# A change to a kernel

A Trainium2 kernel in Tile for eight cores. Each change is traced through the code before it is run; then its result is given, and at the end why.

## The inputs

From the reference program:

~~~python
kernel_name = 'mk_adaln_d1_jaxref_r8_a552fe'
~~~

The reference program's inputs, by name, type and shape, before any split over the cores:

~~~text
L0_attn_x: bfloat16 [2, 1024, 128]
L0_attn_w_dw: bfloat16 [128, 3]
L0_attn_w_pw: bfloat16 [128, 128]
L0_attn_w_qkv: bfloat16 [384, 128]
L0_attn_w_o: bfloat16 [128, 128]
L0_attn_w_gate: bfloat16 [128, 128]
L0_attn_b_gate: bfloat16 [128]
L0_attn_ln_g: bfloat16 [128]
L0_attn_ln_b: bfloat16 [128]
L0_attn_w_moe_gate: bfloat16 [4, 128]
L0_attn_w1: bfloat16 [4, 512, 128]
L0_attn_b1: bfloat16 [4, 512]
L0_attn_w2: bfloat16 [4, 128, 512]
L0_attn_b2: bfloat16 [4, 128]
L0_ffn_wg: bfloat16 [128, 8]
L0_ffn_w_gate: bfloat16 [8, 128, 512]
L0_ffn_w_down: bfloat16 [8, 512, 128]
L0_c: bfloat16 [2, 128]
L0_wmod: bfloat16 [128, 768]
~~~

## The kernel

This version passes the check below.

~~~python
import numpy as np
import concourse.bass as bass
from concourse import mybir
ACT = mybir.ActivationFunctionType
ALU = mybir.AluOpType
AX = mybir.AxisListType
BF = mybir.dt.bfloat16
F32 = mybir.dt.float32
def input_shard_spec():
    return {
        "L0_attn_x": ("core_a", None, None),
        "L0_c": ("core_a", None),
    }
def bc(ap, axis, n):
    shape = list(ap.shape)
    assert shape[axis] == 1
    shape[axis] = n
    return ap.broadcast_to(shape)
def _const_tables():
    import ml_dtypes
    ident = np.eye(128, dtype=np.float32)
    p = np.arange(128)
    s = p % 64
    cmask = (s[:, None] <= np.arange(64)[None, :]).astype(np.float32)
    ltri = (p[:, None] < p[None, :]).astype(np.float32)
    bd = (p[:, None] // 8 == np.arange(16)[None, :]).astype(np.float32)
    m4 = (((p % 32) // 8)[:, None] == np.arange(4)[None, :]).astype(np.float32)
    ca = np.concatenate([ident, cmask, bd, m4], axis=1).astype(ml_dtypes.bfloat16)
    ind = np.zeros((4, 2, 2, 128), np.float32)
    for e in range(4):
        ind[e, e // 2, e % 2, :] = 1.0
    ind = ind.reshape(4, 512).astype(ml_dtypes.bfloat16)
    inv = 1.0 / 10000.0 ** (np.arange(0, 8, 2, dtype=np.float32) / 8)
    th = np.arange(1024, dtype=np.float32)[:, None] * inv[None, :]
    cos = np.cos(th).astype(np.float32)
    sin = np.sin(th).astype(np.float32)
    fi = (p % 8) // 2
    rope = np.zeros((4, 128, 2, 256), np.float32)
    for q in range(4):
        rope[q, :, 0, :] = cos[q * 256:(q + 1) * 256].T[fi]
        rope[q, :, 1, :] = sin[q * 256:(q + 1) * 256].T[fi]
    pc = np.zeros((8, 128, 52), np.float32)
    for c in range(8):
        for r in range(8):
            pc[c, :, r] = float(r // 4 == c // 4 and r < c)
            pc[c, :, 8 + r] = float(r < c)
        pc[c, :, 16] = float(c % 4 != 0)
        pc[c, :, 17] = float(c % 4 == 0)
        tab = np.zeros((128, 2, 2, 4, 2), np.float32)
        for n in range(2):
            t = (c % 4) * 256 + n * 128 + p
            tab[:, n, 0] = cos[t][:, :, None]
            tab[:, n, 1] = sin[t][:, :, None]
        pc[c, :, 20:52] = tab.reshape(128, 32)
    return ca, ltri.astype(ml_dtypes.bfloat16), ind, rope, pc
def kernel(tc, ins, outs):
    nc = tc.nc
    V, S, G, PE, SP = nc.vector, nc.scalar, nc.gpsimd, nc.tensor, nc.sync
    out = outs[0]
    RG = [list(range(8))]
    ca_np, lt_np, ind_np, rope_np, pc_np = _const_tables()
    ca_d = nc.inline_tensor(ca_np, name="ca_tab")
    lt_d = nc.inline_tensor(lt_np, name="lt_tab")
    ind_d = nc.inline_tensor(ind_np, name="ind_tab")
    rope_d = nc.inline_tensor(rope_np, name="rope_tab")
    pc_d = nc.inline_tensor(pc_np, name="pc_tab")
    x_d = ins["L0_attn_x"]
    pid = SP.partition_id()
    q = pid % 4
    with tc.sbuf_pool(name="sb", bufs=1) as sb, tc.psum_pool(name="ps", bufs=1) as ps, tc.manual_schedule():
        cnt = [0]
        def T(shape, dt=BF, name=None, bufs=1, tag=None):
            cnt[0] += 1
            return sb.tile(shape, dt, name=name or f"t{cnt[0]}", tag=tag or name or f"t{cnt[0]}", bufs=bufs)
        def SM(name, dt=F32):
            return ps.tile([128, 512 if dt == F32 else 1024], dt, name=name, tag="sm", bufs=4)
        def BIG(name, n=1024, dt=F32):
            return ps.tile([128, n], dt, name=name, tag="big", bufs=2)
        epst = T([128, 1], F32, "epst")
        V.memset(epst[:], 1e-5)
        xt = T([128, 2, 128], BF, "xt")
        SP.dma_start(out=xt[:], in_=x_d[0, bass.ds(q * 256, 256), :].rearrange("(n p) d -> p n d", p=128))
        xh = T([3, 128], BF, "xh")
        SP.dma_start(out=xh[:], in_=x_d[0, bass.ds((q * 256 + 1021) % 1024, 3), :])
        pc = T([128, 52], F32, "pct")
        SP.dma_start(out=pc[:], in_=pc_d[bass.ds(pid, 1), :, :].rearrange("o p f -> (o p) f"))
        ropek = pc[:, 20:52].rearrange("p (n c f) -> p n c f", n=2, c=2)
        rope = T([128, 2, 256], F32, "rope")
        SP.dma_start(out=rope[:], in_=rope_d[bass.ds(q, 1), :, :, :].rearrange("o p a t -> (o p) a t"))
        ccol = T([128, 1], BF, "ccol")
        S.dma_start(out=ccol[:], in_=ins["L0_c"][:, :].rearrange("o d -> d o"))
        wmod = T([128, 768], BF, "wmod")
        S.dma_start(out=wmod[:, 0:256], in_=ins["L0_wmod"][:, 0:256])
        cb = T([128, 212], BF, "cb")
        S.dma_start(out=cb[:], in_=ca_d[:, :])
        ident = cb[:, 0:128]
        cmask = cb[:, 128:192]
        bdm = cb[:, 192:208]
        wdw = T([128, 3], BF, "wdw")
        S.dma_start(out=wdw[:], in_=ins["L0_attn_w_dw"][:, :])
        wpw = T([128, 128], BF, "wpw")
        G.dma_start(out=wpw[:], in_=ins["L0_attn_w_pw"][:, :])
        wqkv = T([128, 3, 128], BF, "wqkv")
        G.dma_start(out=wqkv[:], in_=ins["L0_attn_w_qkv"][:, :].rearrange("(j p) d -> p j d", p=128))
        wog = T([128, 2, 128], BF, "wog")
        G.dma_start(out=wog[:, 1, :], in_=ins["L0_attn_w_gate"][:, :])
        G.dma_start(out=wog[:, 0, :], in_=ins["L0_attn_w_o"][:, :])
        G.dma_start(out=wmod[:, 256:768], in_=ins["L0_wmod"][:, 256:768])
        bz = T([128, 640], BF, "bz")
        V.memset(bz[:], 0.0)
        b1s = T([128, 512], BF, "b1s")
        V.memset(b1s[:], 0.0)
        ind = T([128, 512], BF, "ind")
        V.memset(ind[:], 0.0)
        nhalf = T([128, 2], F32, "nhalf")
        V.memset(nhalf[:], -0.5)
        ones = T([128, 128], BF, "ones")
        V.memset(ones[:], 1.0)
        vaug = T([128, 2, 16, 9], BF, "vaug")
        V.memset(vaug[:], 1.0)
        dmy = T([128, 1], F32, "dmy")
        S.activation(dmy[:], epst[:], ACT.Exp)
        SP.dma_start(out=bz[0:1, 0:128], in_=ins["L0_attn_b_gate"][:].unsqueeze(0))
        SP.dma_start(out=bz[0:1, 128:640], in_=ins["L0_attn_b2"][:, :].rearrange("e d -> (e d)").unsqueeze(0))
        SP.dma_start(out=b1s[0:4, :], in_=ins["L0_attn_b1"][:, :])
        SP.dma_start(out=ind[0:4, :], in_=ind_d[:, :])
        gbc = T([128, 2], BF, "gbc")
        SP.dma_start(out=gbc[:, 0:1], in_=ins["L0_attn_ln_g"][:].unsqueeze(1))
        SP.dma_start(out=gbc[:, 1:2], in_=ins["L0_attn_ln_b"][:].unsqueeze(1))
        wmg = T([128, 4], BF, "wmg")
        SP.dma_start(out=wmg[:], in_=ins["L0_attn_w_moe_gate"][:, :].rearrange("e d -> d e"), allow_slow_non_contiguous=True)
        wgr = T([128, 8], BF, "wgr")
        SP.dma_start(out=wgr[:], in_=ins["L0_ffn_wg"][:, :])
        ltri = T([128, 128], BF, "ltri")
        SP.dma_start(out=ltri[:], in_=lt_d[:, :])
        def fill(t_, k, n=212):
            for _ in range(k):
                PE.matmul(t_[:, 0:n], ident, cb[:, 0:n], start=True, stop=True)
        st1 = T([128, 3, 6], F32, "st1")
        mv1 = T([128, 3, 2], F32, "mv1")
        ve1 = T([128, 3], F32, "ve1")
        rs1 = T([128, 3], F32, "rs1")
        for n in range(2):
            V.bn_stats(st1[:, n, :], xt[:, n, :])
        for n in range(2):
            V.bn_aggr(mv1[:, n, :], st1[:, n, :])
        V.tensor_scalar(ve1[:, 0:2], mv1[:, 0:2, 1], 1e-5, None, ALU.add)
        G.tensor_tensor(rs1[:, 0:2], ve1[:, 0:2], nhalf[:], ALU.pow)
        V.bn_stats(st1[0:3, 2, :], xh[:])
        V.bn_aggr(mv1[0:3, 2, :], st1[0:3, 2, :])
        V.tensor_scalar(ve1[0:3, 2:3], mv1[0:3, 2, 1:2], 1e-5, None, ALU.add)
        G.tensor_tensor(rs1[0:3, 2:3], ve1[0:3, 2:3], nhalf[0:3, 0:1], ALU.pow)
        w1 = T([128, 4, 4, 128], BF, "w1")
        G.dma_start(out=w1[:], in_=ins["L0_attn_w1"][:, :, :].rearrange("e (p j) d -> p e j d", j=4))
        w2 = T([128, 4, 512], BF, "w2")
        G.dma_start(out=w2[:], in_=ins["L0_attn_w2"][:, :, :].rearrange("e d f -> d e f"))
        wdwf = T([128, 3], F32, "wdwf")
        V.tensor_copy(wdwf[:], wdw[:])
        cex = T([128, 1], F32, "cex")
        S.activation(cex[:], ccol[:], ACT.Tanh, scale=0.5)
        tp0 = SM("tp0", BF)
        tp = SM("tpw", BF)
        wsrc = [wpw[:], wqkv[:, 0, :], wqkv[:, 1, :], wqkv[:, 2, :], wog[:, 1, :], wog[:, 0, :]]
        def wtp(i):
            PE.transpose((tp if i else tp0)[:, i * 128:(i + 1) * 128], wsrc[i], ident)
        wtp(0)
        V.tensor_scalar(cex[:], cex[:], 0.5, 0.5, ALU.mult, ALU.add)
        sc = T([128, 1], BF, "sc")
        V.tensor_tensor(sc[:], cex[:], ccol[:], ALU.mult)
        scb = T([128, 128], BF, "scb")
        V.tensor_copy(scb[:], bc(sc[:], 1, 128))
        mcp = SM("mcp")
        fill(mcp, 10)
        for j in (0, 1):
            PE.matmul(mcp[:, j:j + 1], wmod[:, j * 128:(j + 1) * 128], sc[:], start=True, stop=True)
        for i in range(1, 6):
            wtp(i)
        mrow = SM("mrow")
        PE.matmul(mrow[:, 0:256], scb[:], wmod[:, 0:256], start=True, stop=True)
        for i, j in enumerate((3, 4, 2, 5)):
            PE.matmul(mrow[:, 256 + i:257 + i], wmod[:, j * 128:(j + 1) * 128], sc[:], start=True, stop=True)
        xn = T([128, 2, 128], BF, "xn")
        for n in range(2):
            V.tensor_scalar(xn[:, n, :], xt[:, n, :], mv1[:, n, 0:1], rs1[:, n:n + 1], ALU.subtract, ALU.mult)
        modc = T([128, 4], F32, "modc")
        V.tensor_copy(modc[:, 0:1], mcp[:, 0:1])
        V.tensor_scalar(modc[:, 1:2], mcp[:, 1:2], 1.0, None, ALU.add)
        xnh = T([3, 128], BF, "xnh")
        V.tensor_scalar(xnh[:], xh[:], mv1[0:3, 2, 0:1], rs1[0:3, 2:3], ALU.subtract, ALU.mult)
        modh = T([128, 2], F32, "modh")
        V.tensor_scalar(modh[:], modc[:, 0:2], pc[:, 16:17], None, ALU.mult)
        pwk = T([128, 3, 128], BF, "pwk")
        for k in range(3):
            S.activation(pwk[:, k, :], tp0[:, 0:128], ACT.Copy, scale=wdwf[:, k:k + 1])
        WR = T([128, 6, 128], BF, "WR")
        qk = tp[:, 128:384].rearrange("p (a e) -> p a e", a=2)
        rotv = WR[:, 0:4, :].rearrange("p (a b) (e two) -> p a b e two", b=2, two=2)
        S.copy(WR[:, 0:4, :].rearrange("p (a b) e -> p a b e", b=2)[:, :, 0, :], qk)
        qk2 = qk.rearrange("p a (e two) -> p a e two", two=2)
        S.activation(rotv[:, :, 1, :, 0], qk2[:, :, :, 1], ACT.Copy, scale=-1.0)
        S.copy(rotv[:, :, 1, :, 1], qk2[:, :, :, 0])
        S.copy(WR[:, 4:6, :], tp[:, 384:640].rearrange("p (a e) -> p a e", a=2))
        rows = T([128, 2, 128], F32, "rows")
        S.copy(rows[:], mrow[:, 0:256].rearrange("p (a x) -> p a x", a=2))
        id32 = T([128, 128], F32, "id32")
        G.tensor_copy(id32[:], ident)
        ones32 = T([128, 128], F32, "ones32")
        G.memset(ones32[:], 1.0)
        tx = SM("tx", BF)
        for n in range(2):
            PE.transpose(tx[:, 128 * n:128 * n + 128], xn[:, n, :], ident)
        txh = SM("txh", BF)
        PE.transpose(txh[:, 0:3], xnh[:], ident[0:3, 0:3])
        hT = T([128, 260], BF, "hT")
        h32 = T([128, 260], F32, "h32")
        V.tensor_scalar(hT[:, 3:259], tx[:, 0:256], modc[:, 1:2], modc[:, 0:1], ALU.mult, ALU.add)
        V.tensor_scalar(hT[:, 0:3], txh[:, 0:3], modh[:, 1:2], modh[:, 0:1], ALU.mult, ALU.add)
        S.activation(h32[:, 3:259], tx[:, 0:256], ACT.Identity, scale=modc[:, 1:2], bias=modc[:, 0:1])
        V.tensor_scalar(h32[:, 0:3], txh[:, 0:3], modh[:, 1:2], modh[:, 0:1], ALU.mult, ALU.add)
        wgn = T([128, 128], BF, "wgn")
        S.activation(wgn[:], tp[:, 512:640], ACT.Copy, scale=-1.0)
        wo = T([128, 128], BF, "wo")
        S.activation(wo[:], tp[:, 640:768], ACT.Copy, scale=0.5)
        x1p = SM("x1p")
        for k in range(3):
            PE.matmul(x1p[:, 0:257], pwk[:, k, :], hT[:, k:k + 257], start=(k == 0), stop=(k == 2))
        V.tensor_copy(modc[:, 2:3], mrow[:, 256:257])
        V.tensor_scalar(modc[:, 3:4], mrow[:, 257:258], 1.0, None, ALU.add)
        gcs = T([128, 2], F32, "gcs")
        V.tensor_copy(gcs[:], mrow[:, 258:260])
        gca = T([128, 2], F32, "gca")
        V.scalar_tensor_tensor(gca[:], gcs[:], -1.0, gcs[:], ALU.mult, ALU.max)
        V.tensor_scalar(gcs[:], gcs[:], 0.0, 2.0, ALU.is_ge, ALU.mult)
        V.tensor_scalar(gca[:], gca[:], 0.25, None, ALU.max)
        V.scalar_tensor_tensor(gcs[:], gcs[:], -1.0, gca[:], ALU.add, ALU.mult)
        m4 = T([128, 4], F32, "m4")
        V.tensor_copy(m4[:], cb[:, 208:212])
        x1T = T([128, 258], BF, "x1T")
        V.tensor_tensor(x1T[:, 0:257], x1p[:, 0:257], h32[:, 2:259], ALU.add)
        V.scalar_tensor_tensor(x1T[:, 0:1], x1T[:, 1:2], pc[:, 17:18], x1T[:, 0:1], ALU.mult, ALU.add)
        kp = BIG("kp", 512)
        qp = BIG("qp", 512)
        vp = SM("vp")
        fill(kp, 3)
        xs = [x1T[:, 1 + 128 * n:129 + 128 * n] for n in range(2)]
        for n in range(2):
            PE.matmul(kp[:, n * 256:n * 256 + 256], xs[n], WR[:, 2:4, :].rearrange("p a e -> p (a e)"), start=True, stop=True)
        for n in range(2):
            PE.matmul(vp[:, n * 128:n * 128 + 128], xs[n], WR[:, 4, :], start=True, stop=True)
        for a in range(2):
            PE.matmul(qp[:, a * 256:256 + a * 256], WR[:, a, :], x1T[:, 1:257], start=True, stop=True)
        nmr = T([128, 2], F32, "nmr")
        G.tensor_tensor(nmr[:], mv1[:, 0:2, 0], rs1[:, 0:2], ALU.mult)
        G.tensor_scalar(nmr[:], nmr[:], -1.0, None, ALU.mult)
        htok = T([128, 2, 128], F32, "htok")
        for n in range(2):
            G.tensor_scalar(htok[:, n, :], xt[:, n, :], rs1[:, n:n + 1], nmr[:, n:n + 1], ALU.mult, ALU.add)
        G.tensor_scalar(rows[:, 1, :], rows[:, 1, :], 1.0, None, ALU.add)
        G.tensor_tensor(htok[:], htok[:], bc(rows[:, 1:2, :], 1, 2), ALU.mult)
        G.tensor_tensor(htok[:], htok[:], bc(rows[:, 0:1, :], 1, 2), ALU.add)
        xp = SM("xp")
        for n in range(2):
            for k in range(3):
                PE.matmul(xp[:, n * 128:128 + n * 128], hT[:, 128 * n + 1 + k:128 * n + 129 + k], pwk[:, k, :],
                          start=(n == 0 and k == 0), stop=False, skip_group_check=True)
        dg = T([128, 2, 128], F32, "dg")
        for i in range(2):
            S.activation(dg[:, i, :], ident, ACT.Copy, scale=gcs[:, i:i + 1])
        grp = SM("grp")
        PE.matmul(grp[:, 0:256], ones32[:], dg[:].rearrange("p a e -> p (a e)"), start=True, stop=True)
        x1t = T([128, 2, 128], F32, "x1t")
        kv_ = kp[:, 0:512].rearrange("p (n x) -> p n x", n=2)
        rab = T([128, 2, 2, 128], BF, "rab")
        for c in range(2):
            V.tensor_tensor(rab[:, c].rearrange("p n (h f) -> p n h f", f=8), kv_[:, :, c * 128:(c + 1) * 128].rearrange("p n (h f) -> p n h f", f=8),
                            bc(ropek[:, :, c, :].unsqueeze(2), 2, 16), ALU.mult)
        kr = T([128, 2, 128], BF, "kr")
        V.tensor_tensor(kr[:], rab[:, 0], rab[:, 1], ALU.add)
        ke = T([128, 2, 128], BF, "ke")
        S.copy(vaug[:, :, :, 0:8], vp[:, 0:256].rearrange("p (n h m) -> p n h m", n=2, m=8))
        S.activation(ke[:], kr[:], ACT.Exp)
        kl = T([128, 2, 128], BF, "kl")
        V.tensor_scalar(kl[:], kr[:], 0.0, None, ALU.max)
        ktok = T([128, 2, 128], BF, "ktok")
        V.scalar_tensor_tensor(ktok[:], ke[:], 1.0, kl[:], ALU.min, ALU.add)
        va = [vaug[:, n, :, :].rearrange("p h m -> p (h m)") for n in range(2)]
        stp = SM("stp")
        for n in range(2):
            PE.matmul(stp[:, 0:144], ktok[:, n, :], va[n], start=(n == 0), stop=(n == 1))
        tk = SM("tk", BF)
        for n in range(2):
            PE.transpose(tk[:, n * 128:(n + 1) * 128], ktok[:, n, :], ident)
        s3p = BIG("s3p", 512)
        PE.matmul(s3p[:, 0:144], ktok[:, 0, :], va[0], start=True, stop=True)
        for n in range(2):
            PE.matmul(s3p[:, 144 + n * 144:288 + n * 144], ktok[0:64, n, :], vaug[0:64, n, :, :].rearrange("p h m -> p (h m)"), start=True, stop=True)
        for n in range(2):
            PE.matmul(xp[:, n * 128:128 + n * 128], id32[:], htok[:, n, :], start=False, stop=True, skip_group_check=True)
        gab = T([128, 2, 128], F32, "gab")
        S.copy(gab[:], grp[:, 0:256].rearrange("p (a e) -> p a e", a=2))
        kT = T([128, 256], BF, "kT")
        S.copy(kT[:], tk[:, 0:256])
        gp = BIG("gp", 512)
        for n in range(2):
            o = gp[:, n * 128:128 + n * 128]
            PE.matmul(o, xs[n], WR[:, 5, :], start=True, stop=False)
            PE.matmul(o, x1T[:, 128 * n:128 + 128 * n], wgn[:], start=False, stop=False)
            PE.matmul(o, ones[:], bz[:, 0:128], start=False, stop=True)
        w1T = T([128, 16, 128], BF, "w1T")
        w2T = T([128, 16, 128], BF, "w2T")
        w2v = w2[:].rearrange("d e (p j) -> d e j p", j=4)
        def wtr(get, hh, t_):
            for i in range(8):
                PE.transpose(t_[:, i * 128:(i + 1) * 128], get(2 * hh + i // 4, i % 4), ident)
        def wev(dst, hh, t_):
            S.copy(dst[:, 8 * hh:8 * hh + 8, :], t_[:].rearrange("p (a e) -> p a e", a=8))
        qab = T([128, 2, 256], BF, "qab")
        V.tensor_tensor(qab[:], qp[:, 0:512].rearrange("p (a t) -> p a t", a=2), rope[:], ALU.mult)
        stm = T([128, 16, 9], F32, "stm")
        V.tensor_tensor(stm[:], stp[:, 0:144].rearrange("p (h m) -> p h m", h=16), bc(bdm.unsqueeze(2), 2, 9), ALU.mult)
        qr = T([128, 256], BF, "qr")
        V.tensor_tensor(qr[:], qab[:, 0], qab[:, 1], ALU.add)
        loc = T([128, 9], F32, "loc")
        V.tensor_reduce(loc[:], stm[:].rearrange("p h m -> p m h"), AX.X, ALU.add)
        ev = T([128, 8, 9], F32, "ev")
        with tc.collective(replica_groups=RG, shared_outs=[ev[:]], sems=1) as cc:
            (r,) = cc.sems
            inc = cc.remote_dma_broadcast_einops(ev[:], loc[:], remote_sem=r, repeat="R p f -> S p R f")
            cc.wait_inc(r, inc, acquire=[ev[:]])
        fup = T([128, 8, 512], BF, "fup")
        fdn = T([128, 8, 4, 128], BF, "fdn")
        V.memset(fdn[0:1, 0, 0, 0:1], 0.0)
        V.memset(fdn[0:1, 4, 0, 0:1], 0.0)
        V.memset(fup[0:1, 0, 0:1], 0.0)
        V.memset(fup[0:1, 4, 0:1], 0.0)
        for hh in range(2):
            SP.dma_start(out=fdn[:, 4 * hh:4 * hh + 4], in_=ins["L0_ffn_w_down"][4 * hh:4 * hh + 4, :, :].rearrange("e (p j) d -> p e j d", j=4))
        for hh in range(2):
            SP.dma_start(out=fup[:, 4 * hh:4 * hh + 4], in_=ins["L0_ffn_w_gate"][4 * hh:4 * hh + 4, :, :].rearrange("e d f -> d e f"))
        gbf = T([128, 2], F32, "gbf")
        G.tensor_copy(gbf[:], gbc[:])
        pmk = T([128, 8, 128], BF, "pmk")
        qx = T([128, 256], BF, "qx")
        S.activation(qx[:], qr[:], ACT.Exp)
        s3c = T([128, 432], BF, "s3c")
        S.copy(s3c[:], s3p[:, 0:432])
        s3 = T([128, 3, 144], BF, "pst")
        G.tensor_tensor(s3[:].rearrange("p a (h m) -> p a h m", m=9), s3c[:].rearrange("p (a h m) -> p a h m", a=3, m=9),
                        bc(bc(bdm.unsqueeze(1).unsqueeze(3), 1, 3), 3, 9), ALU.mult)
        S.copy(x1t[:], xp[:, 0:256].rearrange("p (n d) -> p n d", n=2))
        G.tensor_tensor(bz[0:1, 128:640].rearrange("p (e d) -> p e d", e=4), bz[0:1, 128:640].rearrange("p (e d) -> p e d", e=4), bc(gab[0:1, 0:1, :], 1, 4), ALU.mult)
        ql = T([128, 256], BF, "ql")
        V.tensor_scalar(ql[:], qr[:], 0.0, None, ALU.max)
        V.tensor_scalar(w2[:], w2[:], gcs[:, 0:1], None, ALU.mult)
        qT = T([128, 256], BF, "qT")
        V.scalar_tensor_tensor(qT[:], qx[:], 1.0, ql[:], ALU.min, ALU.add)
        qe = T([128, 4, 256], BF, "qe")
        for j in range(4):
            if j < 3:
                V.tensor_scalar(qe[:, j, :], qT[:], m4[:, j:j + 1], None, ALU.mult)
            else:
                S.activation(qe[:, j, :], qT[:], ACT.Copy, scale=m4[:, j:j + 1])
        gt = T([128, 2, 128], F32, "gt")
        S.activation(gt[:], gp[:, 0:256].rearrange("p (n d) -> p n d", n=2), ACT.Tanh, scale=0.5)
        scp = []
        for g in range(4):
            sp_ = SM(f"sc{g}")
            scp.append(sp_)
            if g == 0:
                fill(sp_, 3)
            for n in range(2):
                for hf in range(2):
                    c0 = n * 128 + hf * 64
                    PE.matmul(sp_[64 * hf:64 * hf + 64, n * 256:(n + 1) * 256],
                              kT[32 * g:32 * g + 32, c0:c0 + 64], qe[32 * g:32 * g + 32, :, c0:c0 + 64],
                              start=True, stop=True)
        pm = T([128, 8, 9], F32, "pm")
        V.tensor_tensor(pm[:], ev[:], bc(pc[:, 0:8].unsqueeze(2), 2, 9), ALU.mult)
        pr = T([128, 9], F32, "pr")
        V.tensor_reduce(pr[:], pm[:].rearrange("p r m -> p m r"), AX.X, ALU.add)
        pbd = T([128, 16, 9], BF, "pbd")
        V.tensor_tensor(pbd[:], bc(bdm.unsqueeze(2), 2, 9), bc(pr[:].unsqueeze(1), 1, 16), ALU.mult)
        sco = []
        for g in range(4):
            s_ = T([128, 2, 4, 64], BF, f"s{g}")
            sv = s_[:].rearrange("p n h t -> p (n h) t")
            if g < 1:
                V.tensor_tensor(sv, scp[g][:].rearrange("p (a t) -> p a t", t=64), bc(cmask.unsqueeze(1), 1, 8), ALU.mult)
            else:
                su = T([128, 8, 64], BF, f"su{g}")
                S.copy(su[:], scp[g][:].rearrange("p (a t) -> p a t", t=64))
                V.tensor_tensor(sv, su[:], bc(cmask.unsqueeze(1), 1, 8), ALU.mult)
            sco.append(s_)
        R2 = range(2)
        ups, hids, dns = {}, {}, {}
        def bias(u):
            L, n, pr_ = u
            if u == F10:
                ups[u] = [SM(f"up010{i}") for i in R2]
                for i in R2:
                    for j in range(4):
                        PE.matmul(ups[u][i][:, j * 128:(j + 1) * 128], b1s[:].rearrange("e (p j) -> e j p", j=4)[:, j, :],
                                  ind[:, i * 128:(i + 1) * 128], start=(j == 0), stop=False, skip_group_check=True)
                return
            if u not in ups:
                ups[u] = BIG(f"up{L}{n}{pr_}")
            if L == 0:
                for j in range(4):
                    PE.matmul(ups[u][:, j * 256:(j + 1) * 256], b1s[:].rearrange("e (p j) -> e j p", j=4)[:, j, :],
                              ind[:, pr_ * 256:(pr_ + 1) * 256], start=(j % 2 == 0), stop=False, skip_group_check=True)
        F00, F01, F10, F11 = [(0, n, p_) for n in R2 for p_ in R2]
        M = {(n, p_): (1, n, p_) for n in R2 for p_ in range(4)}
        nump = BIG("nump")
        for n in range(2):
            PE.matmul(nump[:, n * 512:n * 512 + 144], qT[:, n * 128:(n + 1) * 128], pbd[:].rearrange("p h m -> p (h m)"), start=True, stop=False, skip_group_check=True)
        PE.matmul(nump[:, 512:656], qT[:, 128:256], s3[:, 0, :], start=False, stop=False, skip_group_check=True)
        for n in range(2):
            PE.matmul(nump[64:128, n * 512:n * 512 + 144], qT[:, n * 128 + 64:n * 128 + 128], s3[:, 1 + n, :], start=False, stop=False, skip_group_check=True)
        def intra(g):
            for pair in (((0, 0), (1, 1)), ((1, 0), (0, 1))):
                for h in range(4 * g, 4 * g + 4):
                    for n, hf in pair:
                        PE.matmul(nump[64 * hf:64 * hf + 64, n * 512 + h * 9:n * 512 + h * 9 + 9],
                                  sco[g][64 * hf:64 * hf + 64, n, h % 4, :],
                                  vaug[64 * hf:64 * hf + 64, n, h, :], start=False, stop=(g == 3), skip_group_check=True)
        ups[F00] = BIG("up000")
        tw = []
        fill(ups[F00], 1)
        intra(0)
        tw.append(SM("tw10", BF))
        wtr(lambda e, j: w1[:, e, j, :], 0, tw[0])
        wev(w1T, 0, tw[0])
        intra(1)
        intra(2)
        intra(3)
        tw.append(SM("tw11", BF))
        wtr(lambda e, j: w1[:, e, j, :], 1, tw[1])
        wev(w1T, 1, tw[1])
        nv = nump[:].rearrange("p (n x) -> p n x", n=2)[:, :, 0:144].rearrange("p n (h m) -> p n h m", m=9)
        den = T([128, 2, 16], F32, "den")
        at = T([128, 2, 128], BF, "at")
        atT = T([128, 2, 128], BF, "atT")
        x2 = T([128, 2, 128], F32, "x2")
        st2 = T([128, 2, 6], F32, "st2")
        mv2 = T([128, 2, 2], F32, "mv2")
        rs2 = T([128, 2], F32, "rs2")
        xn2 = T([128, 2, 128], F32, "xn2")
        h1T = T([128, 2, 128], BF, "h1T")
        for n in R2:
            V.tensor_scalar(den[:, n, :], nv[:, n, :, 8], 1e-6, None, ALU.add)
        for n in R2:
            V.reciprocal(den[:, n, :], den[:, n, :])
        for n in R2:
            V.tensor_tensor(at[:, n, :].rearrange("p (h m) -> p h m", m=8), nv[:, n, :, 0:8], bc(den[:, n, :].unsqueeze(2), 2, 8), ALU.mult)
        def gfold(e):
            G.tensor_tensor(fdn[:, e], fdn[:, e], bc(gab[:, 1:2, :], 1, 4), ALU.mult)
        for e in (0, 1, 2, 3, 4):
            gfold(e)
        ta = [SM(f"ta{n}", BF) for n in R2]
        ao = []
        for n in R2:
            PE.transpose(ta[n][:, 0:128], at[:, n, :], ident)
        tw.append(SM("tw20", BF))
        for i in range(4):
            PE.transpose(tw[2][:, i * 128:(i + 1) * 128], w2v[:, i // 4, i % 4, :], ident)
        for n in R2:
            V.tensor_copy(atT[:, n, :], ta[n][:, 0:128])
        for n in R2:
            ao.append(SM(f"ao{n}"))
            PE.matmul(ao[n][:, 0:128], atT[:, n, :], wo[:], start=True, stop=True)
        for i in range(4, 8):
            PE.transpose(tw[2][:, i * 128:(i + 1) * 128], w2v[:, i // 4, i % 4, :], ident)
        wev(w2T, 0, tw[2])
        tw.append(SM("tw21", BF))
        wtr(lambda e, j: w2v[:, e, j, :], 1, tw[3])
        wev(w2T, 1, tw[3])
        S.activation(dmy[:], epst[:], ACT.Silu)
        for n in R2:
            V.scalar_tensor_tensor(x2[:, n, :], gt[:, n, :], 1.0, ao[n][:, 0:128], ALU.add, ALU.mult)
        for n in R2:
            V.tensor_tensor(x2[:, n, :], x2[:, n, :], x1t[:, n, :], ALU.add)
        for n in R2:
            V.bn_stats(st2[:, n, :], x2[:, n, :])
        ve2 = T([128, 2], F32, "ve2")
        for n in R2:
            V.bn_aggr(mv2[:, n, :], st2[:, n, :])
            V.tensor_scalar(ve2[:, n:n + 1], mv2[:, n, 1:2], 1e-5, None, ALU.add)
            G.tensor_tensor(rs2[:, n:n + 1], ve2[:, n:n + 1], nhalf[:, 0:1], ALU.pow)
        xb = T([128, 2, 128], F32, "xb")
        G.tensor_tensor(xb[:], x2[:], bc(gab[:, 0:1, :], 1, 2), ALU.mult)
        G.tensor_tensor(xb[:], xb[:], xt[:], ALU.add)
        for e in (5, 6, 7):
            gfold(e)
        io = T([128, 8], F32, "io")
        G.iota(io[:], [[1, 8]], base=0, channel_multiplier=0, allow_small_or_imprecise_dtypes=True)
        wgf = T([128, 8], F32, "wgf")
        G.tensor_copy(wgf[:], wgr[:])
        G.tensor_copy(pmk[:], bc(pc[:, 8:16].unsqueeze(2), 2, 128))
        def up(u):
            L, n, pr_ = u
            for j in range(4):
                for i in R2:
                    e = pr_ * 2 + i
                    o = ups[u][i][:, j * 128:j * 128 + 128] if u == F10 else ups[u][:, j * 256 + i * 128:j * 256 + i * 128 + 128]
                    if L == 0:
                        PE.matmul(o, w1T[:, e * 4 + j, :], h1T[:, n, :], start=False, stop=True, skip_group_check=True)
                    else:
                        PE.matmul(o, fup[:, e, :].rearrange("d (p j) -> d j p", j=4)[:, j, :], h2T[:, n, :], start=True, stop=True)
        def act(u):
            L, n, pr_ = u
            hids[u] = T([128, 4, 2, 128], BF, f"hid{L}{n}{pr_}", bufs=5, tag="hid")
            if u == F10:
                for i in R2:
                    S.activation(hids[u][:, :, i, :], ups[u][i][:].rearrange("p (j t) -> p j t", j=4), ACT.Silu)
                return
            S.activation(hids[u][:].rearrange("p j i t -> p (j i t)"), ups[u][:], ACT.Gelu if L else ACT.Silu)
        def down(u):
            L, n, pr_ = u
            if L == 1 and n == 0 and pr_ % 2 == 1:
                t_, off = dns[(L, n, pr_ - 1)][0], 256
            else:
                t_, off = SM(f"dn{L}{n}{pr_}"), 0
            dns[u] = (t_, off)
            if L == 0:
                PE.matmul(t_[:, off:off + 256], ones[:], bz[:, 128 + pr_ * 256:384 + pr_ * 256], start=True, stop=False, skip_group_check=True)
            for i in R2:
                e = pr_ * 2 + i
                for j in range(4):
                    PE.matmul(t_[:, off + i * 128:off + i * 128 + 128], hids[u][:, j, i, :], w2T[:, e * 4 + j, :] if L == 0 else fdn[:, e, j, :],
                              start=(L == 1 and j == 0), stop=(j == 3), skip_group_check=(L == 0))
        def dn(L, n, e):
            t_, off = dns[(L, n, e // 2)]
            return t_[:, off + (e % 2) * 128:off + (e % 2) * 128 + 128]
        mx = T([128, 2], F32, "mx")
        lg = T([128, 2, 4], F32, "lg")
        tg = T([128, 2, 4], F32, "tg")
        gw = T([128, 2, 4], F32, "gw")
        bias(F00)
        bias(F01)
        lgt = SM("lgt")
        def warm(t_, k):
            for _ in range(k):
                PE.matmul(t_[:, 0:512], ident, w1T[:, 0:4, :].rearrange("p a e -> p (a e)"), start=True, stop=True)
        warm(lgt, 3)
        t2 = [lgt[:, 128 * n:128 * n + 128] for n in R2]
        for n in R2:
            V.tensor_scalar(xn2[:, n, :], x2[:, n, :], mv2[:, n, 0:1], rs2[:, n:n + 1], ALU.subtract, ALU.mult)
        for n in R2:
            PE.transpose(t2[n], xn2[:, n, :], id32[:])
        for n in R2:
            V.tensor_scalar(h1T[:, n, :], t2[n], gbf[:, 0:1], gbf[:, 1:2], ALU.mult, ALU.add)
        lgq = SM("lgq")
        lgp = [lgq[:, 4 * n:4 + 4 * n] for n in R2]
        def weave(*lists):
            lists = [list(l) for l in lists]
            while any(lists):
                for l in lists:
                    if l:
                        l.pop(0)()
        def gate_in(n):
            return [lambda: V.tensor_reduce(mx[:, n:n + 1], lgp[n], AX.X, ALU.max),
                    lambda: V.tensor_scalar(lg[:, n, :], lgp[n], mx[:, n:n + 1], None, ALU.subtract)]
        def gate_tanh(n):
            S.activation(tg[:, n, :], lg[:, n, :], ACT.Tanh, scale=0.5)
        def gate_out(n):
            return [lambda: V.tensor_scalar(lg[:, n, :], tg[:, n, :], -1.0, 1.0, ALU.mult, ALU.add),
                    lambda: V.reciprocal(lg[:, n, :], lg[:, n, :]),
                    lambda: V.scalar_tensor_tensor(lg[:, n, :], tg[:, n, :], 1.0, lg[:, n, :], ALU.add, ALU.mult),
                    lambda: V.tensor_reduce(mx[:, n:n + 1], lg[:, n, :], AX.X, ALU.add),
                    lambda: V.reciprocal(mx[:, n:n + 1], mx[:, n:n + 1]),
                    lambda: V.tensor_scalar(gw[:, n, :], lg[:, n, :], mx[:, n:n + 1], None, ALU.mult)]
        up(F00)
        act(F00)
        for n in R2:
            PE.matmul(lgp[n], h1T[:, n, :], wmg[:], start=True, stop=True)
        weave(gate_in(0), gate_in(1))
        gate_tanh(0)
        gate_tanh(1)
        up(F01)
        act(F01)
        weave(gate_out(0), gate_out(1))
        bias(F10)
        up(F10)
        act(F10)
        down(F00)
        down(F01)
        bias(F11)
        up(F11)
        act(F11)
        dmy2 = T([128, 1], F32, "dmy2")
        S.activation(dmy2[:], epst[:], ACT.Gelu)
        down(F10)
        down(F11)
        acc1 = [xb[:, n, :] for n in R2]
        xr = T([128, 2, 128], F32, "xr")
        st3 = T([128, 2, 6], F32, "st3")
        mv3 = T([128, 2, 2], F32, "mv3")
        rs3 = T([128, 2], F32, "rs3")
        xn3 = T([128, 2, 128], F32, "xn3")
        h2T = T([128, 2, 128], BF, "h2T")
        h2f = T([128, 2, 128], F32, "h2f")
        m8 = T([128, 2, 8], F32, "m8")
        i8 = T([128, 2, 8], mybir.dt.uint32, "i8")
        i8f = T([128, 2, 2], F32, "i8f")
        mk = T([128, 2, 2, 8], BF, "mk")
        def ffn1_acc(n, pr_):
            for e in (2 * pr_, 2 * pr_ + 1):
                if e == 3:
                    na = xr[:, n, :]
                else:
                    na = T([128, 128], F32, f"a{n}{e}", bufs=4, tag="acc")[:]
                V.scalar_tensor_tensor(na, dn(0, n, e), gw[:, n, e:e + 1], acc1[n], ALU.mult, ALU.add)
                acc1[n] = na
        ve3 = T([128, 2], F32, "ve3")
        def ln3a(n):
            V.bn_stats(st3[:, n, :], xr[:, n, :])
            V.bn_aggr(mv3[:, n, :], st3[:, n, :])
            V.tensor_scalar(ve3[:, n:n + 1], mv3[:, n, 1:2], 1e-5, None, ALU.add)
            G.tensor_tensor(rs3[:, n:n + 1], ve3[:, n:n + 1], nhalf[:, 0:1], ALU.pow)
        def ln3b(n):
            V.tensor_scalar(xn3[:, n, :], xr[:, n, :], mv3[:, n, 0:1], rs3[:, n:n + 1], ALU.subtract, ALU.mult)
        t3 = {}
        def h2(n):
            t3[n] = SM(f"t3{n}")
            PE.transpose(t3[n][:, 0:128], xn3[:, n, :], id32[:])
            if n == 0:
                S.activation(h2T[:, n, :], t3[n][:, 0:128], ACT.Identity, scale=modc[:, 3:4], bias=modc[:, 2:3])
                S.activation(h2f[:, n, :], t3[n][:, 0:128], ACT.Identity, scale=modc[:, 3:4], bias=modc[:, 2:3])
            else:
                V.tensor_scalar(h2f[:, n, :], t3[n][:, 0:128], modc[:, 3:4], modc[:, 2:3], ALU.mult, ALU.add)
                V.tensor_copy(h2T[:, n, :], h2f[:, n, :])
        def logits(n):
            PE.matmul(t3[n][:, 128:136], h2f[:, n, :], wgf[:], start=True, stop=True)
        def route(n):
            return [lambda: V.max(m8[:, n, :], t3[n][:, 128:136]),
                    lambda: V.max_index(i8[:, n, :], m8[:, n, :], t3[n][:, 128:136]),
                    lambda: V.tensor_copy(i8f[:, n, :], i8[:, n, 0:2]),
                    lambda: V.tensor_tensor(mk[:, n], bc(io[:].unsqueeze(1), 1, 2), bc(i8f[:, n, :].unsqueeze(2), 2, 8), ALU.is_equal)]
        mkv = mk[:].rearrange("p n c e -> p n (c e)")
        ld = T([128, 2, 8], F32, "ld")
        tt = T([128, 2, 8], F32, "tt")
        ta1 = T([128, 2, 8], F32, "ta1")
        pe_ = T([128, 2, 8], F32, "pe_")
        ssum = T([128, 2], F32, "ssum")
        p12 = T([128, 2], F32, "p12")
        g12 = T([128, 2, 2], F32, "g12")
        wm = T([128, 2, 2, 8], F32, "wm")
        def gates_ld(n):
            return [lambda: V.tensor_tensor(ld[:, n, :], m8[:, n, :], bc(m8[:, n, 0:1], 1, 8), ALU.subtract)]
        def gates_tanh(n):
            S.activation(tt[:, n, :], ld[:, n, :], ACT.Tanh, scale=0.5)
        def gates(n):
            return [lambda: V.tensor_scalar(ta1[:, n, :], tt[:, n, :], -1.0, 1.0, ALU.mult, ALU.add),
                    lambda: V.reciprocal(ta1[:, n, :], ta1[:, n, :]),
                    lambda: V.scalar_tensor_tensor(pe_[:, n, :], tt[:, n, :], 1.0, ta1[:, n, :], ALU.add, ALU.mult),
                    lambda: V.tensor_reduce(ssum[:, n:n + 1], pe_[:, n, :], AX.X, ALU.add),
                    lambda: V.tensor_scalar(p12[:, n:n + 1], pe_[:, n, 1:2], 1.0, None, ALU.add),
                    lambda: V.scalar_tensor_tensor(p12[:, n:n + 1], ssum[:, n:n + 1], 1e-9, p12[:, n:n + 1], ALU.mult, ALU.max),
                    lambda: V.reciprocal(g12[:, n, 0:1], p12[:, n:n + 1]),
                    lambda: V.tensor_tensor(g12[:, n, 1:2], g12[:, n, 0:1], pe_[:, n, 1:2], ALU.mult),
                    lambda: V.tensor_tensor(wm[:, n], mk[:, n], bc(g12[:, n, :].unsqueeze(2), 2, 8), ALU.mult)]
        bias(M[0, 0])
        warm(ups[M[0, 0]], 2)
        ffn1_acc(0, 0)
        ffn1_acc(0, 1)
        ln3a(0)
        ffn1_acc(1, 0)
        ln3b(0)
        ffn1_acc(1, 1)
        h2(0)
        ln3a(1)
        up(M[0, 0])
        act(M[0, 0])
        logits(0)
        bias(M[0, 1])
        up(M[0, 1])
        act(M[0, 1])
        ln3b(1)
        r0 = route(0)
        weave(r0[:2], gates_ld(0))
        h2(1)
        weave(r0[2:])
        bias(M[0, 2])
        up(M[0, 2])
        gates_tanh(0)
        act(M[0, 2])
        logits(1)
        r1, ga0, ga1 = route(1), gates(0), gates(1)
        cs = T([128, 16], BF, "cs")
        cs_op = [lambda: V.tensor_tensor(cs[:], mkv[:, 0, :], mkv[:, 1, :], ALU.add)]
        weave(r1[:1] + gates_ld(1) + r1[1:] + cs_op, ga0[:5])
        gates_tanh(1)
        down(M[0, 0])
        ec = T([128, 8, 16], BF, "ec")
        with tc.collective(replica_groups=RG, shared_outs=[ec[:]], sems=1) as cc:
            (r,) = cc.sems
            inc = cc.remote_dma_broadcast_einops(ec[:], cs[:], remote_sem=r, repeat="R p f -> S p R f")
            cc.wait_inc(r, inc, acquire=[ec[:]])
        weave(ga0[5:], ga1)
        bias(M[0, 3])
        up(M[0, 3])
        act(M[0, 3])
        down(M[0, 1])
        bias(M[1, 0])
        up(M[1, 0])
        act(M[1, 0])
        cp = SM("cp")
        PE.matmul(cp[:, 0:32], ltri[:], mk[:].rearrange("p n c e -> p (n c e)"), start=True, stop=False, skip_group_check=True)
        PE.matmul(cp[:, 16:32], ones[:], mkv[:, 0, :], start=False, stop=False, skip_group_check=True)
        cpv = cp[:, 0:32].rearrange("p (n f) -> p n f", n=2)
        for r_ in range(8):
            PE.matmul(cpv, pmk[:, r_, :], bc(ec[:, r_:r_ + 1, :], 1, 2), start=False, stop=False, skip_group_check=True)
        for r_ in range(8):
            PE.matmul(cpv[:, :, 8:16], ones[:], bc(ec[:, r_:r_ + 1, 0:8], 1, 2), start=False, stop=(r_ == 7), skip_group_check=True)
        wk_ = T([128, 2, 2, 8], F32, "wk_")
        V.scalar_tensor_tensor(wk_[:].rearrange("p n c e -> p (n c e)"), cp[:, 0:32], 512.0, wm[:].rearrange("p n c e -> p (n c e)"), ALU.is_lt, ALU.mult)
        we = T([128, 2, 8], F32, "we")
        V.tensor_tensor(we[:], wk_[:, :, 0, :], wk_[:, :, 1, :], ALU.add)
        fin = T([128, 2, 128], BF, "fin")
        every = [T([32, 8, 512], BF, f"every{n}") for n in R2]
        orow = out[:, :, :].flatten().rearrange("(r n p f) -> n p r f", r=8, n=2, p=32)
        def send(n):
            with tc.collective(replica_groups=RG, shared_outs=[every[n][:]], sems=1) as cc:
                (r,) = cc.sems
                inc = cc.remote_dma_broadcast_einops(every[n][:], fin[:, n, :], remote_sem=r, repeat="R (p k) d -> S p R (k d)", sizes={"k": 4})
                cc.wait_inc(r, inc, acquire=[every[n][:]])
            SP.dma_start(out=orow[n], in_=every[n][:])
        def macc(n, e, src, dst=None):
            if dst is None:
                dst = T([128, 128], F32, f"m{n}{e}", bufs=6, tag="macc")[:]
            if src is None:
                V.tensor_scalar(dst, dn(1, n, e), we[:, n, e:e + 1], None, ALU.mult)
            else:
                V.scalar_tensor_tensor(dst, dn(1, n, e), we[:, n, e:e + 1], src, ALU.mult, ALU.add)
            return dst
        hl = []
        def last_up(e):
            ul = BIG(f"ul{e}", 512)
            for j in range(4):
                PE.matmul(ul[:, j * 128:j * 128 + 128], fup[:, e, :].rearrange("d (p j) -> d j p", j=4)[:, j, :], h2T[:, 1, :], start=True, stop=True)
            hl.append(T([128, 4, 128], BF, f"hl{e}"))
            S.activation(hl[-1][:].rearrange("p j t -> p (j t)"), ul[:], ACT.Gelu)
        down(M[0, 2])
        bias(M[1, 1])
        up(M[1, 1])
        act(M[1, 1])
        down(M[0, 3])
        bias(M[1, 2])
        up(M[1, 2])
        act(M[1, 2])
        down(M[1, 0])
        a, b = xr[:, 0, :], None
        for e in range(0, 8, 2):
            a = macc(0, e, a)
            b = macc(0, e + 1, b)
        V.tensor_tensor(fin[:, 0, :], a, b, ALU.add)
        send(0)
        last_up(6)
        down(M[1, 1])
        last_up(7)
        down(M[1, 2])
        lasts = []
        c, d = xr[:, 1, :], None
        for e in (0, 2, 4):
            c = macc(1, e, c)
            d = macc(1, e + 1, d)
        for i in R2:
            dl = SM(f"dl{i}")
            for j in range(4):
                PE.matmul(dl[:, 0:128], hl[i][:, j, :], fdn[:, 6 + i, j, :], start=(j == 0), stop=(j == 3))
            lasts.append(dl)
        dns[(1, 1, 3)] = (lasts[0], 0)
        c = macc(1, 6, c)
        dns[(1, 1, 3)] = (lasts[1], -128)
        d = macc(1, 7, d)
        V.tensor_tensor(fin[:, 1, :], c, d, ALU.add)
        send(1)
~~~

## The check

Each version is built for the chip and then run in the instruction-level simulator with its race detector on. The run must end, and the outputs must be finite and agree with the reference within bounds. A version can fail by a data race, a semaphore race, a deadlock, NaN or inf, wrong values, a read of memory that it has not written, or a refusal by the build. The simulator fills memory that was never written with NaN and refuses most reads of bytes that still belong to an earlier tile. Tile gives a tile its slot at its first write; tiles of one tag take their slots in the order in which the code first writes them, while other ready work may be reordered; a deadlock over slots is found when the kernel is built. The race detector takes semaphore waits and drains, with what follows from them, as order. Queue order serves between TensorE's matmuls and transposes, except in the row-tile case below; on another engine it does not order a compute instruction's write after an earlier compute instruction's read, whatever the distance. It also counts as data races, when nothing orders them, two engines on one PSUM bank and 32-partition quadrant, reads included; two matmuls from different row tiles of one tiling mode into one bank and quadrant; and two Pool instructions in which different Q7 cores both read or both write the same 16 partitions, the cores being counted from each operand's start partition. A wait on an engine's compute instruction covers its earlier compute instructions. Most reads of SBUF or PSUM bytes last written under another tensor's name are refused, padding included.

## Change 1, to the kernel above

~~~diff
--- before.py
+++ after.py
@@ -402,6 +402,9 @@
                         PE.matmul(ups[u][i][:, j * 128:(j + 1) * 128], b1s[:].rearrange("e (p j) -> e j p", j=4)[:, j, :],
                                   ind[:, i * 128:(i + 1) * 128], start=(j == 0), stop=False, skip_group_check=True)
                 return
+            if u in SPLIT:
+                ups[u] = [SM(f"up{L}{n}{pr_}{i}") for i in R2]
+                return
             if u not in ups:
                 ups[u] = BIG(f"up{L}{n}{pr_}")
             if L == 0:
@@ -410,6 +413,7 @@
                               ind[:, pr_ * 256:(pr_ + 1) * 256], start=(j % 2 == 0), stop=False, skip_group_check=True)
         F00, F01, F10, F11 = [(0, n, p_) for n in R2 for p_ in R2]
         M = {(n, p_): (1, n, p_) for n in R2 for p_ in range(4)}
+        SPLIT = (F10, M[0, 2])
         nump = BIG("nump")
         for n in range(2):
             PE.matmul(nump[:, n * 512:n * 512 + 144], qT[:, n * 128:(n + 1) * 128], pbd[:].rearrange("p h m -> p (h m)"), start=True, stop=False, skip_group_check=True)
@@ -501,17 +505,19 @@
             for j in range(4):
                 for i in R2:
                     e = pr_ * 2 + i
-                    o = ups[u][i][:, j * 128:j * 128 + 128] if u == F10 else ups[u][:, j * 256 + i * 128:j * 256 + i * 128 + 128]
+                    o = ups[u][i][:, j * 128:j * 128 + 128] if u in SPLIT else ups[u][:, j * 256 + i * 128:j * 256 + i * 128 + 128]
                     if L == 0:
                         PE.matmul(o, w1T[:, e * 4 + j, :], h1T[:, n, :], start=False, stop=True, skip_group_check=True)
                     else:
                         PE.matmul(o, fup[:, e, :].rearrange("d (p j) -> d j p", j=4)[:, j, :], h2T[:, n, :], start=True, stop=True)
-        def act(u):
+        def act(u, mid=lambda: None):
             L, n, pr_ = u
             hids[u] = T([128, 4, 2, 128], BF, f"hid{L}{n}{pr_}", bufs=5, tag="hid")
-            if u == F10:
+            if u in SPLIT:
                 for i in R2:
-                    S.activation(hids[u][:, :, i, :], ups[u][i][:].rearrange("p (j t) -> p j t", j=4), ACT.Silu)
+                    S.activation(hids[u][:, :, i, :], ups[u][i][:].rearrange("p (j t) -> p j t", j=4), ACT.Gelu if L else ACT.Silu)
+                    if i == 0:
+                        mid()
                 return
             S.activation(hids[u][:].rearrange("p j i t -> p (j i t)"), ups[u][:], ACT.Gelu if L else ACT.Silu)
         def down(u):
@@ -683,14 +689,13 @@
         bias(M[0, 2])
         up(M[0, 2])
         gates_tanh(0)
-        act(M[0, 2])
+        act(M[0, 2], lambda: gates_tanh(1))
+        down(M[0, 0])
         logits(1)
         r1, ga0, ga1 = route(1), gates(0), gates(1)
         cs = T([128, 16], BF, "cs")
         cs_op = [lambda: V.tensor_tensor(cs[:], mkv[:, 0, :], mkv[:, 1, :], ALU.add)]
         weave(r1[:1] + gates_ld(1) + r1[1:] + cs_op, ga0[:5])
-        gates_tanh(1)
-        down(M[0, 0])
         ec = T([128, 8, 16], BF, "ec")
         with tc.collective(replica_groups=RG, shared_outs=[ec[:]], sems=1) as cc:
             (r,) = cc.sems
@@ -704,6 +709,7 @@
         bias(M[1, 0])
         up(M[1, 0])
         act(M[1, 0])
+        down(M[0, 2])
         cp = SM("cp")
         PE.matmul(cp[:, 0:32], ltri[:], mk[:].rearrange("p n c e -> p (n c e)"), start=True, stop=False, skip_group_check=True)
         PE.matmul(cp[:, 16:32], ones[:], mkv[:, 0, :], start=False, stop=False, skip_group_check=True)
@@ -740,7 +746,6 @@
                 PE.matmul(ul[:, j * 128:j * 128 + 128], fup[:, e, :].rearrange("d (p j) -> d j p", j=4)[:, j, :], h2T[:, 1, :], start=True, stop=True)
             hl.append(T([128, 4, 128], BF, f"hl{e}"))
             S.activation(hl[-1][:].rearrange("p j t -> p (j t)"), ul[:], ACT.Gelu)
-        down(M[0, 2])
         bias(M[1, 1])
         up(M[1, 1])
         act(M[1, 1])
@@ -748,11 +753,19 @@
         bias(M[1, 2])
         up(M[1, 2])
         act(M[1, 2])
+        t_ = dns[M[0, 0]][0]
+        y = T([128, 4, 128], BF, "y")
+        V.tensor_tensor(y[:], t_[:, 0:512].rearrange("p (e d) -> p e d", e=4), bc(we[:, 0, 0:4].unsqueeze(2), 2, 128), ALU.mult)
+        fac = SM("fac")
+        for i in range(4):
+            PE.matmul(fac[:, 0:128], ident, y[:, i, :], start=(i == 0), stop=(i == 3))
         down(M[1, 0])
-        a, b = xr[:, 0, :], None
-        for e in range(0, 8, 2):
-            a = macc(0, e, a)
-            b = macc(0, e + 1, b)
+        b = macc(0, 5, None)
+        xf = T([128, 128], F32, "xf")
+        V.tensor_tensor(xf[:], fac[:, 0:128], xr[:, 0, :], ALU.add)
+        a = macc(0, 4, xf[:])
+        b = macc(0, 7, b)
+        a = macc(0, 6, a)
         V.tensor_tensor(fin[:, 0, :], a, b, ALU.add)
         send(0)
         last_up(6)
~~~

### Trace

1. The diff, hunk by hunk.
 - `bias`: a unit in `SPLIT` gets two `SM` tiles (tag "sm", 4 slots, one bank each) instead of one `BIG` (tag "big").
 - `SPLIT = (F10, M[0, 2])` is defined after `M`.
 - `up` selects the split layout by `u in SPLIT`. `act` gains `mid`, picks Gelu for L=1, and calls `mid()` after the first half.
 - Routing: `act(M[0, 2], lambda: gates_tanh(1))`, then `down(M[0, 0])`, both ahead of `logits(1)` and the weave. The later `gates_tanh(1)` and `down(M[0, 0])` are removed.
 - `down(M[0, 2])` moves ahead of `cp`, so its old line goes.
 - The accumulation for n=0, experts 0 to 3, becomes `y` (bf16), four identity matmuls into `fac`, then `xf`. Experts 4 to 7 keep `macc`.

2. Names and shapes of the split unit. `bias` and `act` look up `SPLIT` at call time. `bias(F00)`, the first call, comes after the definition. F10 still returns in its own earlier branch, with its bias matmuls. For M[0,2], `up` writes `ups[u][i][:, j*128:j*128+128]` for j=0..3, so all 512 fp32 columns of each bank are filled with `start=True`. The activation reads `(j t)` as [128,4,128] and writes `hids[u][:, :, i, :]`, also [128,4,128]. Both i halves fill the whole hid tile, and these shapes agree.

3. Does the "sm" rotation still close? The first writes from the end of FFN 1 are dn000, dn001, dn010, dn011, t30, t31, up1020, up1021, dn100, dn102, cp, fac, dn110, dn111, dn112, dl0, dl1.
 - t30, t31, up1020 and up1021 follow dn000 to dn011, whose reads are the `ffn1_acc` calls, all issued earlier.
 - dn100 follows t30, last read by `route(0)`'s `max_index`, issued in the earlier weave.
 - dn102 follows t31, last read in `r1`, issued before it.
 - cp follows up1020 and fac follows up1021, each read only by `act(M[0, 2])`.
 - dn110 comes four first writes after dn100, read now only by `y`, which stands before `down(M[1, 0])`.
 - dn111 comes four first writes after dn102, read by the `macc(0, 4..7)` calls before it. dn112 comes four after cp, read by `wk_`.
 - dl0 comes four first writes after fac, read by `xf`; dl1 comes four after dn110, read by `macc(1, 0)` and `macc(1, 1)`.

 Every releasing read precedes the next claim in code order, so no slot cycle forms here.

4. "big" and "hid". With M[0,2] gone, "big" runs M00, M01, M03, M10, M11, M12, ul6, ul7, and each `act` of two tiles back is already issued. "hid" has 5 slots: M11 reuses M00's after `down(M[0, 0])`, and M12 reuses M01's after `down(M[0, 1])`. Moving `down(M[0, 2])` earlier only frees its slot sooner. Its operands are `hids[M[0,2]]`, whose two halves were issued well before, and `fdn` for experts 4 and 5, folded by `gfold`.

5. The moved `gates_tanh(1)`: who writes its input? Its body is `S.activation(tt[:, n, :], ld[:, n, :], ACT.Tanh, scale=0.5)`, so it reads `ld[:, 1, :]`. The writer is `gates_ld(1)`, the lambda `V.tensor_tensor(ld[:, n, :], m8[:, n, :], bc(m8[:, n, 0:1], 1, 8), ALU.subtract)`. In code order the instructions are:
 - `weave(r0[:2], gates_ld(0))` writes `ld[:, 0, :]`, columns 0 to 7 of 16.
 - `gates_tanh(0)` reads `ld[:, 0, :]`.
 - `act(M[0, 2], lambda: gates_tanh(1))`: at i=0 the first half is issued, `mid()` runs at once, and the tanh reads `ld[:, 1, :]`, columns 8 to 15. At i=1 the second half is issued.
 - `down(M[0, 0])`, then `logits(1)`.
 - `weave(r1[:1] + gates_ld(1) + ...)` finally writes `ld[:, 1, :]`.

6. Can the lambda postpone the read? `mid()` is a plain Python call inside the loop over `R2`, so the instruction is created there. The values it needs do not exist yet: `m8[:, 1, :]` comes from `r1[0]`, whose input `t3[1][:, 128:136]` comes from `logits(1)`, issued afterwards. Dependencies are tracked from accesses already seen, so the later subtract becomes a write after a read and must wait for the tanh. The tracking preserves the wrong order rather than repairing it.

7. Could those columns hold something from elsewhere? `ld = T([128, 2, 8], F32, "ld")` has its own tag with one buffer. The only writers of `ld` are `gates_ld(0)` and `gates_ld(1)`; no memset touches it. Columns 8 to 15 have therefore never been written when ScalarE reads them. The old `gates_tanh(1)` after the weave is gone, so nothing recomputes `tt[:, 1, :]` either.

8. Where the bad values go. `gates(1)` uses `tt[:, 1, :]` for `ta1`, `pe_`, `ssum`, `p12`, `g12` and `wm[:, 1]`, then `wk_`, `we[:, 1, :]` and `fin[:, 1, :]`. A NaN would follow that path to the output if the first read were let through.

9. Does the new order hang instead? The tanh waits on no writer of its columns; `gates_ld(1)` waits on the tanh, which follows the first half of `act(M[0, 2])` on ScalarE, which follows `up(M[0, 2])` on TensorE. That chain ends, so no cycle.

10. The `y`/`fac` path. `y` takes one PSUM input (`t_[:, 0:512]`, filled by `down(M[0, 0])` and, at offset 256, `down(M[0, 1])`) and one SBUF input, `we[:, 0, 0:4]`, written earlier. The Trainium skill's PSUM page limits a VectorE instruction to one PSUM tensor input, which is kept. `fac` accumulates four bf16 products with `start` only on the first, in its own bank, then `xf` adds `xr[:, 0, :]`. Experts 4 to 7 follow, so the sum is complete, with a small bf16 rounding.

11. Weighing. The slot rotations, the split layout and the `y`/`fac` sum close. The read of `ld[:, 1, :]` before any write is fixed by trace order and is met on every schedule. It should be reported as a read of never-written memory; the NaN that fills those bytes is the same fault seen one step later, so E is the near alternative.

Verdict before the run: it reads memory that it has not written, or goes out of bounds (chance of passing: 3 in 100).

### Result

The version read memory that it had not written, or went out of bounds.

~~~text
concourse.bass_interp.WorkerFailure: Worker process crashed during simulation: 1 (exit code 1), 2 (exit code 1), 3 (exit code 1), 4 (exit code 1), 5 (exit code 1), 6 (exit code 1), 7 (exit code 1), 8 (exit code 1)
Worker 1 raised RuntimeError: Attempt to read data for sbuf tensor ld_751 (id: 129) accessed memory that's uninitialized
(The other workers' errors are in this exception's `raised`, and on stderr.)
~~~

## Trying a fix

Steps 5 to 7 found this. `ld_751` is the tile `ld`; all eight workers stop because `mid()` issues `gates_tanh(1)` before `gates_ld(1)` writes `ld[:, 1, :]`. Moving `act(M[0, 2], lambda: gates_tanh(1))` behind the weave supplies the writer and keeps the tanh between the two halves.

~~~diff
--- before.py
+++ after.py
@@ -690,5 +690,4 @@
         up(M[0, 2])
         gates_tanh(0)
-        act(M[0, 2], lambda: gates_tanh(1))
         down(M[0, 0])
         logits(1)
@@ -697,4 +696,5 @@
         cs_op = [lambda: V.tensor_tensor(cs[:], mkv[:, 0, :], mkv[:, 1, :], ALU.add)]
         weave(r1[:1] + gates_ld(1) + r1[1:] + cs_op, ga0[:5])
+        act(M[0, 2], lambda: gates_tanh(1))
         ec = T([128, 8, 16], BF, "ec")
         with tc.collective(replica_groups=RG, shared_outs=[ec[:]], sems=1) as cc:
~~~

The tanh now follows the subtract that fills its input, and still precedes `gates(1)`. Nothing in `down(M[0, 0])`, `logits(1)` or the weave needs the Gelu halves, so no wait closes a cycle. The order of first writes in "sm" stays the same, and `cp` and `fac` still come after both halves. The remaining risk is a second fault in the `y` and `fac` path, such as its bf16 rounding against the bounds, which looks small. Chance of passing: 90 in 100.

The patched version passed the check.

The pass confirms that the tanh now finds its input written; the patched version was not run on a chip. It cures the fault without adding more order than needed: ScalarE still gets the first half, the tanh and the second half in that order, so no part of the change is given up. The `y`/`fac` sum stayed within the bounds, but no run tested that hunk alone.

## Why change 1 failed

Tile orders instructions from accesses already traced: a writer issued later becomes a write after a read and cannot supply it. Before the change, `gates_tanh(1)` stood behind the weave that wrote its operand.

A chip would be harmed: the tanh would take whatever lay in `ld`, and `gates(1)` would carry it through `wm[:, 1]` and `we[:, 1, :]` into `fin[:, 1, :]`. That was not run.

The trace in hindsight. The forecast before the first run was right, by the real cause. Step 5 decided it by listing issue order; steps 6 and 7 closed the escapes, and both hold.

Recounted: `ld[:, 1, :]` is columns 8 to 15 of 16; the 17 first writes listed for "sm" match the code from `down(F00)` on, and each slot's previous reader is issued before the claim.

The failing version was built and reached the simulator, so the build found no deadlock over slots; its run stopped at `ld` and settles nothing about the `y`/`fac` sum. The patched version passed with the split layout, the rotations and that sum in place, which supports steps 3, 4 and 10 in the simulator.

To carry over. When a change hands an existing call to a helper as a callback, find the exact point at which the helper invokes it, and check that the writer of every operand it reads has been issued by then.
